# Rework of the per-row step schedule, an earlier b2 term in layer 0, and a later part1 prefetch in pass 3

A Trainium2 kernel in raw Bass, reviewed for correctness before it was run.

## The reference

~~~python
import numpy as np
import jax
import jax.numpy as jnp
def _softmax(x, axis=-1):
    return jax.nn.softmax(x, axis=axis)
def _gelu(x):
    return jax.nn.gelu(x, approximate=True)
def _silu(x):
    return jax.nn.silu(x)
def _sigmoid(x):
    return jax.nn.sigmoid(x)
def _layernorm(x, axis=-1, eps=1e-05):
    m = jnp.mean(x, axis=axis, keepdims=True)
    v = jnp.var(x, axis=axis, keepdims=True)
    return (x - m) / jnp.sqrt(v + eps)
def _scatter_add(tgt, idx, src, axis=0):
    return tgt.at[idx].add(src)
def _segment_sum(src, seg, n):
    return jax.ops.segment_sum(src, seg, n)
kernel_name = 'mk_adj_preln_d2_adj_r2_c83c4f'
def setup_inputs(seed: int=0):
    np.random.seed(seed)
    _w = jnp.asarray
    def _rec_inputs():
        import jax
        import jax.numpy as jnp
        _gk = jax.random.key(seed)
        x = -0.0002928 + 1 * jax.random.normal(jax.random.fold_in(_gk, 1), (4096, 256), jnp.float32)
        _w = (1.0 + jnp.arange(4096, dtype=jnp.float32)) ** (-0.5)
        _w = _w / _w.mean()
        _pij = jnp.clip(0.000976562 * _w[:, None] * _w[None, :], 0.0, 1.0)
        _a = jax.random.uniform(jax.random.fold_in(_gk, 2), (4096, 4096)) < _pij
        _a = jnp.logical_or(_a, jnp.eye(4096, dtype=bool))
        _af = _a.astype(jnp.float32)
        _af = _af * jax.random.uniform(jax.random.fold_in(_gk, 3), (4096, 4096), jnp.float32, 0.05, 1)
        adj = _af
        return (x, adj)
    x, adj = _rec_inputs()
    def _L0_gnn_setup():
        import jax, jax.numpy as jnp
        import numpy as np
        N, IN_F, OUT_F = (4096, 256, 256)
        HID = OUT_F // 2
        key = jax.random.key(seed)
        ks = jax.random.split(key, 6)
        x = jax.random.normal(ks[0], (N, IN_F), dtype=jnp.float32)
        adj = jax.random.uniform(ks[1], (N, N), dtype=jnp.float32)
        W1 = jax.random.normal(ks[2], (HID, IN_F), dtype=jnp.float32) * np.sqrt(2.0 / IN_F)
        b1 = jnp.zeros((HID,), dtype=jnp.float32)
        W2 = jax.random.normal(ks[3], (OUT_F, HID), dtype=jnp.float32) * np.sqrt(2.0 / HID)
        b2 = jnp.zeros((OUT_F,), dtype=jnp.float32)
        return {'x': x, 'adj': adj, 'W1': W1, 'b1': b1, 'W2': W2, 'b2': b2}
    _L0_gnn_all = _L0_gnn_setup()
    _L0_gnn_in = {k: v for k, v in _L0_gnn_all.items() if k in ('W1', 'b1', 'W2', 'b2')}
    del _L0_gnn_all
    def _L1_gnn_setup():
        import jax, jax.numpy as jnp
        import numpy as np
        N = 4096
        DIN = 256
        DOUT = 256
        key = jax.random.key(seed)
        k1, k2, k3 = jax.random.split(key, 3)
        x = jax.random.normal(k1, (N, DIN), dtype=jnp.float32)
        adj = jax.random.uniform(k2, (N, N), dtype=jnp.float32)
        W = jax.random.normal(k3, (DIN, DOUT), dtype=jnp.float32) * (1.0 / np.sqrt(DIN))
        b = jnp.zeros((DOUT,), dtype=jnp.float32)
        return {'x': x, 'adj': adj, 'W': W, 'b': b}
    _L1_gnn_all = _L1_gnn_setup()
    _L1_gnn_in = {k: v for k, v in _L1_gnn_all.items() if k in ('W', 'b')}
    del _L1_gnn_all
    return {'x': x, 'adj': adj, 'L0_gnn_W1': _L0_gnn_in['W1'], 'L0_gnn_b1': _L0_gnn_in['b1'], 'L0_gnn_W2': _L0_gnn_in['W2'], 'L0_gnn_b2': _L0_gnn_in['b2'], 'L1_gnn_W': _L1_gnn_in['W'], 'L1_gnn_b': _L1_gnn_in['b']}
def reference(x, adj, L0_gnn_W1, L0_gnn_b1, L0_gnn_W2, L0_gnn_b2, L1_gnn_W, L1_gnn_b):
    import jax
    import jax.numpy as jnp
    def _L0_gnn_ref(x, adj, W1, b1, W2, b2):
        import jax, jax.numpy as jnp
        import numpy as np
        N, IN_F, OUT_F = (4096, 256, 256)
        HID = OUT_F // 2
        h = x @ W1.T + b1
        h = h @ W2.T + b2
        A = adj + jnp.eye(adj.shape[0], dtype=adj.dtype)
        rowsum = A.sum(axis=1)
        r_inv_sqrt = jnp.power(rowsum, -0.5)
        r_inv_sqrt = jnp.where(jnp.isinf(r_inv_sqrt), 0.0, r_inv_sqrt)
        A = r_inv_sqrt[:, None] * A * r_inv_sqrt[None, :]
        return A.astype(jnp.float32) @ h.astype(jnp.float32)
    def _L1_gnn_ref(x, adj, W, b):
        import jax, jax.numpy as jnp
        import numpy as np
        N = 4096
        DIN = 256
        DOUT = 256
        rowsum = adj.sum(axis=1)
        d_inv_sqrt = jnp.where(rowsum > 0, rowsum ** (-0.5), 0.0)
        normalized_adj = d_inv_sqrt[:, None] * adj * d_inv_sqrt[None, :]
        support = normalized_adj @ x
        out = support @ W + b
        return jax.nn.relu(out)
    h = jnp.maximum(_layernorm(x, axis=-1), 0.0)
    x = x + _L0_gnn_ref(h, adj, L0_gnn_W1, L0_gnn_b1, L0_gnn_W2, L0_gnn_b2)
    h = jnp.maximum(_layernorm(x, axis=-1), 0.0)
    x = x + _L1_gnn_ref(h, adj, L1_gnn_W, L1_gnn_b)
    return x
_drawn_inputs = setup_inputs
def setup_inputs(seed=0):
    import zlib
    import numpy as np
    out = dict(_drawn_inputs(seed))
    spreads = {'L0_gnn_b1': (0.0, 0.1), 'L0_gnn_b2': (0.0, 0.1), 'L1_gnn_b': (0.0, 0.1)}
    factors = {}
    for name, (base, spread) in spreads.items():
        noise = np.random.default_rng([zlib.crc32(name.encode()), seed]).standard_normal(out[name].shape)
        drawn = base * np.exp(spread * noise) if base else spread * noise
        out[name] = jnp.asarray(drawn.astype(out[name].dtype))
    for name, factor in factors.items():
        out[name] = (out[name] * factor).astype(out[name].dtype)
    return out
~~~

## The kernel before

This version passed the check below.

~~~python
from contextlib import ExitStack
import concourse.bass as bass
from concourse import mybir
P = 128
BL = 32
F32 = mybir.dt.float32
F32R = mybir.dt.float32r
ALU = mybir.AluOpType
ACT = mybir.ActivationFunctionType
AX = mybir.AxisListType
LN_EPS = 1e-5
TINY = 1e-30
def is_first(i):
    return isinstance(i, int) and i == 0
def segment(eng, trips, peel, body):
    start = 0
    if peel:
        body(0)
        start = 1
    with eng.Fori(start, trips) as i:
        body(i)
def gnn_kernel(nc, x, adj, W1, b1, W2, b2, W, b, out):
    N, DF = x.shape
    HID = W1.shape[0]
    T = N // P
    KF = DF // P
    G = P // BL
    NG = N // G
    QT = 4
    QW = QT * P
    QC = QT * BL
    NQ = T // QT
    SR = 8
    SQ = SR // QT
    NB = T // SR
    RING = 4
    U4 = 4
    U2 = 2
    UW = HID + 2
    AHEAD = 2
    MINE = RING - 1
    q1, q2, q3, n = [], {}, {}, 0
    for B in range(NB):
        q1.append(n)
        n += SR * SQ * B
    for B in reversed(range(NB)):
        q2[B] = n
        n += SR * (NQ - SQ * B)
    Q2 = q2[NB - 1]
    for B in reversed(range(NB)):
        q3[B] = n
        n += SR * SQ * (B + 1)
    P0 = T - SR
    def m_row(m):
        return m * -1 + (T - 1)
    def steps(late, soon):
        return [(*x, 2) for x in late] + [(*x, 1) for x in soon]
    HEAD = ("evac", "combine", "turn", "copy")
    TAIL = ("project", "finish", "norm", "y", "split")
    USUAL = {
        K: steps(zip(TAIL, late), zip(HEAD, soon)) for K, late, soon in (
            (8, (0, 1, 2, 4, 5), (3, 4, 5, 7)), (6, (0, 1, 1, 3, 4), (3, 3, 4, 5)),
            (4, (1, 1, 2, 3, 3), (2, 2, 3, 3)))}
    USUAL[2] = [("project", 0, 2), ("finish", 0, 2), ("norm", 1, 2), ("evac", 1, 1), ("combine", 1, 1),
                ("turn", 1, 1), ("copy", 1, 1), ("y", 1, 2), ("split", 1, 2)]
    EARLY = {
        K: steps(zip(TAIL, late), zip(HEAD + TAIL, soon)) for K, late, soon in (
            (8, (0, 0, 1, 2, 2), (2, 2, 3, 4, 4, 5, 5, 6, 6)), (6, (0, 0, 0, 1, 1), (1, 1, 2, 2, 3, 3, 3, 4, 4)),
            (4, (0, 0, 0, 0, 0), (0, 0, 1, 1, 1, 1, 1, 2, 2)))}
    FINAL = steps(zip(TAIL, (0,) * 5), zip(HEAD + TAIL, (0,) * 9))
    def quads_of(pas, B):
        if pas == 2:
            return list(range(SQ * B, SQ * (B + 1))) + list(reversed(range(SQ * (B + 1), NQ)))
        return list(reversed(range(SQ * (B + 1))))
    with ExitStack() as ctx:
        def sb(name, shape, dt=F32):
            return ctx.enter_context(nc.sbuf_tensor(name, shape, dt))
        def sem(name):
            return ctx.enter_context(nc.semaphore(name))
        with ExitStack() as early_ctx:
            rows = early_ctx.enter_context(nc.sbuf_tensor("rows", [P, U4, N], F32))
        strips = sb("strips", [P, U2, N])
        Y = sb("Y", [P, T, 2, DF], F32R)
        xs = sb("xs", [P, T, DF])
        U = sb("U", [P, T, 2, UW], F32R)
        part0 = sb("part0", [P, P0, UW])
        tq = sb("tq", [P, RING, QW])
        hi = sb("hi", [P, RING, QW], F32R)
        lo = sb("lo", [P, RING, QW], F32R)
        ident = sb("ident", [P, P])
        ident_r = sb("ident_r", [P, P], F32R)
        W1T = sb("W1T", [P, KF, HID])
        W2T = sb("W2T", [P, DF])
        Wm = sb("Wm", [P, KF, DF])
        b1_all = sb("b1_all", [P, HID])
        b2_all = sb("b2_all", [P, DF])
        b_all = sb("b_all", [P, DF])
        d1 = sb("d1", [P, T])
        d2 = sb("d2", [P, T])
        expo = sb("expo", [P, T])
        sums = sb("sums", [P, U4, G])
        pick = sb("pick", [P, (2 * G - 1) * BL])
        rowsum = sb("rowsum", [P, U2])
        stats = sb("stats", [P, 2, 6])
        mv = sb("mv", [P, 2, 2])
        stats_x = sb("stats_x", [P, T, 6])
        mv_x = sb("mv_x", [P, T, 2])
        ln_x = sb("ln_x", [P, 4, T])
        deg = sb("deg", [P, 4])
        mask = sb("mask", [P, 4])
        rstd = sb("rstd", [P, 4])
        ln_scale = sb("ln_scale", [P, 2])
        ln_bias = sb("ln_bias", [P, 2])
        h = sb("h", [P, 2, DF])
        colT = sb("colT", [P, 2, DF])
        w_in = colT
        ut = sb("ut", [P, 2, UW])
        us = sb("us", [P, 2, UW])
        accb0 = sb("accb0", [P, 2, UW])
        accb1 = sb("accb1", [P, 2, DF])
        agg = sb("agg", [P, 2, DF])
        stage = sb("stage", [P, 2, DF])
        part1 = sb("part1", [P, 2, DF])
        spill = nc.dram_tensor("spill", (P0, P, DF), F32).ap()
        ps = ctx.enter_context(nc.psum_tensor("ps", [P, 8, 512], F32))
        def acc0(k):
            return ps[:, k, :]
        def acc1(k):
            return ps[:, 2 + k, :]
        def sum_bank(k):
            return ps[:, 6 + k, 0:1]
        def fin(k):
            return ps[:, 4 + k, :]
        const_in = sem("const_in")
        x_in = sem("x_in")
        ident_ok = sem("ident_ok")
        ident_r_ok = sem("ident_r_ok")
        wT_ps = sem("wT_ps")
        wT_ok = sem("wT_ok")
        row_in = [sem(f"row_in{i}") for i in range(U4)]
        strip_in = [sem(f"strip_in{i}") for i in range(U2)]
        pick_ok = sem("pick_ok")
        sum_act = sem("sum_act")
        sum_ps = sem("sum_ps")
        sum_ok = sem("sum_ok")
        stats_ok = sem("stats_ok")
        ln_ok = sem("ln_ok")
        h_ok = sem("h_ok")
        hT_ps = sem("hT_ps")
        hT_ok = sem("hT_ok")
        u_ps = sem("u_ps")
        u_read = sem("u_read")
        deg_ok = sem("deg_ok")
        U_ok = sem("U_ok")
        quad_T = sem("quad_T")
        row_T = sem("row_T")
        hi_ok = sem("hi_ok")
        lo_ok = sem("lo_ok")
        lo_pool = sem("lo_pool")
        quad_M = sem("quad_M")
        accb0_ok = sem("accb0_ok")
        accb1_ok = sem("accb1_ok")
        comb0 = sem("comb0")
        comb1 = sem("comb1")
        agg_ok = sem("agg_ok")
        agg_ps = sem("agg_ps")
        aggT_ok = sem("aggT_ok")
        fin_ps = sem("fin_ps")
        fin_read = sem("fin_read")
        Y_ok = sem("Y_ok")
        stage_ok = sem("stage_ok")
        stage_st = [sem(f"stage_st{i}") for i in range(2)]
        part1_in = [sem(f"part1_in{i}") for i in range(2)]
        dve_step = sem("dve_step")
        pool_step = sem("pool_step")
        waited = sem("waited")
        block = ctx.enter_context(nc.Block())
        def wait_apart(eng, s, n):
            eng.wait_ge(s, n)
            eng.sem_inc(waited, 1)
        adj_blocks = adj.rearrange("(g t k) (h c) -> t g h k c", g=G, k=BL, h=G)
        out_rows = out.rearrange("(g t k) f -> t g k f", g=G, k=BL)
        def ring(base, i, rows_of_step, K, local):
            return i * (rows_of_step * K // RING) + (base // RING + local // RING), local % RING
        class Row:
            def __init__(self, pas, B, i, k, m, d):
                back = k < d and is_first(i)
                self.pas, own, m = pas, B + 1 if back else B, m - d
                if own == NB:
                    self.pas, own, m = pas - 1, 0, m + T
                self.m = m
                self.n = (self.pas - 2) * T + m
                self.r = m_row(m)
                self.k = (k - d) % 2
                self.layer0 = self.pas == 2
                self.layer1 = self.pas == 3 or own < NB - 1
                self.part = own > 0 if self.pas == 2 else own < NB - 1
        def due(pas, B, i, k, m, q, K):
            first = is_first(i) and (pas == 2 or B == NB - 1)
            plan = EARLY[K] if first and k == 0 and K > 2 else USUAL[K]
            for step, at, d in plan:
                if at != q or (first and d == 2 and k == 1):
                    continue
                if pas == 2 and B == NB - 1 and is_first(i) and k < d:
                    continue
                yield step, Row(pas, B, i, k, m, d)
        def last_steps():
            for step, _, d in FINAL:
                yield step, Row(3, 0, 1, 0, T, d)
        def run_passes(eng, passes):
            for B in reversed(range(NB)):
                segment(eng, SR // U2, True, passes(2, B))
            for B in reversed(range(NB)):
                segment(eng, SR // U2, B >= NB - 2, passes(3, B))
        n_all = n
        @block.sync
        def _(sp):
            sp.dma_start(w_in[:, 0, :], W1).then_inc(const_in, 16)
            sp.dma_start(w_in[:, 1, :].rearrange("p (k h) -> p k h", k=KF),
                         W2.rearrange("(k p) h -> p k h", p=P)).then_inc(const_in, 16)
            def load_row(r, s):
                for g in range(G):
                    sp.dma_start(rows[:, s, g * NG:(g + 1) * NG], adj_blocks[r, g]).then_inc(row_in[s], 16)
            load_row(0, 0)
            load_row(1, 1)
            x_groups = x.rearrange("(g t k) f -> g k t f", g=G, k=BL)
            for g in range(G):
                sp.dma_start(xs[g * BL:(g + 1) * BL, :, :], x_groups[g]).then_inc(x_in, 16)
            for dst, src, s in ((b1_all, b1, stage_st[0]), (b2_all, b2, stage_st[1]), (b_all, b, const_in)):
                sp.dma_start(dst[:, :], src.rearrange("(a n) -> a n", a=1).to_broadcast([P, src.shape[0]])
                             ).then_inc(s, 16)
            sp.dma_start(Wm[:, :, :], W.rearrange("(k p) f -> p k f", p=P)).then_inc(const_in, 16)
            for s in range(2, U4):
                load_row(s, s)
            def next_rows(transposed):
                def body(i):
                    for s in range(U4):
                        r = U4 * i + s
                        wait_apart(sp, sum_act, 1 + G * (r - U4 + 1))
                        if transposed:
                            wait_apart(sp, row_T, r - U4 - SR + 1)
                        load_row(r, s)
                return body
            with sp.Fori(1, 3) as i:
                next_rows(False)(i)
            with sp.Fori(3, T // U4) as i:
                next_rows(True)(i)
            def load_strip(pas, B, m, k):
                r = m_row(m)
                a, z = (SQ * B * QC, NG) if pas == 2 else (0, SQ * (B + 1) * QC)
                for g in range(G):
                    sp.dma_start(strips[:, k, g * NG + a:g * NG + z],
                                 adj_blocks[r, g][:, :, a:z]).then_inc(strip_in[k], 16)
            def load_part1(m, k):
                wait_apart(sp, agg_ok, T + m - 1)
                sp.dma_start(part1[:, k, :], spill[m_row(m)]).then_inc(part1_in[k], 16)
            def strips_of(pas, B):
                def body(i):
                    for k in range(U2):
                        m = SR * (NB - 1 - B) + U2 * i + k
                        if pas == 2 and isinstance(m, int) and m < U2:
                            wait_apart(sp, sum_act, 1 + G * (T - U4 + k + 1))
                            wait_apart(sp, row_T, P0 - U4 + k + 1)
                        else:
                            wait_apart(sp, row_T, P0 + (pas - 2) * T + m - U2 + 1)
                        load_strip(pas, B, m, k)
                        if pas == 3 and B < NB - 1:
                            load_part1(m, k)
                return body
            for B in reversed(range(NB)):
                segment(sp, SR // U2, B >= NB - 2, strips_of(2, B))
            for B in reversed(range(NB)):
                segment(sp, SR // U2, B == NB - 1, strips_of(3, B))
            for k in range(U2):
                sp.wait_ge(stage_st[k], 16 + 16 * (P0 + T) // 2)
        @block.gpsimd
        def _(pool):
            nc.gpsimd.memset(expo[:, :], -0.5)
            nc.gpsimd.memset(ident[:, :], 0.0).then_inc(pool_step, 1)
            pool.wait_ge(pool_step, 1)
            nc.gpsimd.affine_select(out=ident[:, :], in_=ident[:, :], compare_op=ALU.not_equal, fill=1.0,
                                    base=0, pattern=[[-1, P]], channel_multiplier=1).then_inc(ident_ok, 1)
            pool.wait_ge(ident_ok, 1)
            nc.gpsimd.tensor_copy(ident_r[:, :], ident[:, :]).then_inc(ident_r_ok, 1)
            pool.sem_inc(Y_ok, 2)
            class Steps:
                def __init__(self, n):
                    self.n = n
                def __call__(self, ins):
                    ins.then_inc(pool_step, 1)
                    self.n = self.n + 1
                    wait_apart(pool, pool_step, self.n)
            step = Steps(1)
            pool.wait_ge(stats_ok, T)
            nc.gpsimd.tensor_scalar(ln_x[:, 2, :], mv_x[:, :, 0], -1.0, None, ALU.mult)
            step(nc.gpsimd.tensor_scalar(ln_x[:, 0, :], mv_x[:, :, 1], LN_EPS, None, ALU.add))
            step(nc.gpsimd.tensor_tensor(ln_x[:, 1, :], ln_x[:, 0, :], expo[:, :], ALU.pow))
            nc.gpsimd.tensor_tensor(ln_x[:, 3, :], ln_x[:, 2, :], ln_x[:, 1, :], ALU.mult).then_inc(ln_ok, 1)
            pool.wait_ge(ln_ok, 1)
            pool.sem_inc(ln_ok, 1)
            def lower(g, j):
                if j < MINE:
                    return
                pool.wait_ge(hi_ok, RING * g + j + 1)
                nc.gpsimd.tensor_tensor(lo[:, j, :], tq[:, j, :], hi[:, j, :].bitcast(F32), ALU.subtract
                                        ).then_inc(lo_pool, 1)
            def degrees(r, s):
                step = Steps(3 + STEPS1 * r)
                wait_apart(pool, sum_ok, r + 1)
                nc.gpsimd.tensor_copy(deg[:, 0:1], rowsum[:, s % 2:s % 2 + 1])
                step(nc.gpsimd.tensor_scalar(deg[:, 1:2], rowsum[:, s % 2:s % 2 + 1], 1.0, None, ALU.add))
                nc.gpsimd.tensor_scalar(mask[:, 0:2], deg[:, 0:2], 0.0, None, ALU.is_gt)
                step(nc.gpsimd.tensor_scalar(deg[:, 2:4], deg[:, 0:2], TINY, None, ALU.max))
                step(nc.gpsimd.tensor_tensor(mask[:, 2:4], deg[:, 2:4], expo[:, 0:2], ALU.pow))
                nc.gpsimd.tensor_tensor(d2[:, bass.ds(r, 1)], mask[:, 2:3], mask[:, 0:1], ALU.mult)
                nc.gpsimd.tensor_tensor(d1[:, bass.ds(r, 1)], mask[:, 3:4], mask[:, 1:2], ALU.mult
                                        ).then_inc(deg_ok, 1)
            STEPS1, STEPS2 = 3, 3
            def pass1(B):
                K = SQ * B
                def body(i):
                    for s in range(U4):
                        r = SR * B + U4 * i + s
                        for q in range(max(K, 1)):
                            if q == min(1, max(K, 1) - 1) and not (isinstance(r, int) and r == 0):
                                degrees(r - 1, s - 1)
                            if K:
                                lower(*ring(q1[B], i, U4, K, s * K + q))
                return body
            for B in range(NB):
                segment(pool, SR // U4, B == 0, pass1(B))
            degrees(T - 1, U4 - 1)
            pool.wait_ge(deg_ok, T)
            def after(step_name, row):
                if row.pas == 3:
                    return
                k, m, r = row.k, row.m, row.r
                if step_name == "norm":
                    step = Steps(3 + STEPS1 * T + STEPS2 * m)
                    wait_apart(pool, stats_ok, T + m + 1)
                    step(nc.gpsimd.tensor_scalar(rstd[:, 0:1], mv[:, k, 1:2], LN_EPS, None, ALU.add))
                    step(nc.gpsimd.tensor_tensor(rstd[:, 1:2], rstd[:, 0:1], expo[:, 0:1], ALU.pow))
                    step(nc.gpsimd.tensor_tensor(ln_scale[:, k:k + 1], rstd[:, 1:2], d2[:, bass.ds(r, 1)],
                                                 ALU.mult))
                    nc.gpsimd.tensor_scalar(ln_bias[:, k:k + 1], mv[:, k, 0:1], ln_scale[:, k:k + 1], -1.0,
                                            ALU.mult, ALU.mult).then_inc(ln_ok, 1)
                if step_name == "split":
                    wait_apart(pool, h_ok, T + m + 1)
                    nc.gpsimd.tensor_tensor(Y[:, r, 1, :], h[:, k, :], Y[:, r, 0, :].bitcast(F32),
                                            ALU.subtract).then_inc(Y_ok, 1)
            def passes(pas, B):
                K = len(quads_of(pas, B))
                base = (q2 if pas == 2 else q3)[B]
                def body(i):
                    for k in range(U2):
                        m = SR * (NB - 1 - B) + U2 * i + k
                        for q in range(K):
                            lower(*ring(base, i, U2, K, k * K + q))
                            for step, row in due(pas, B, i, k, m, q, K):
                                after(step, row)
                return body
            run_passes(pool, passes)
        @block.scalar
        def _(act):
            act.sem_inc(sum_act, 1)
            act.wait_ge(wT_ps, 1)
            nc.scalar.activation(W1T[:, :, :].rearrange("p k h -> p (k h)"), ps[:, 0, 0:KF * HID], ACT.Copy)
            nc.scalar.activation(W2T[:, :], ps[:, 1, 0:DF], ACT.Copy).then_inc(wT_ok, 1)
            def upper(g, j):
                act.wait_ge(quad_T, RING * g + j + 1)
                act.wait_ge(quad_M, RING * g + j + 1)
                nc.scalar.activation(hi[:, j, :], tq[:, j, :], ACT.Copy).then_inc(hi_ok, 1)
            def evac0(e, r, k, done):
                act.wait_ge(quad_M, RING + done)
                act.wait_ge(comb0, e + 1)
                nc.scalar.activation(accb0[:, k, :], acc0(k)[:, UW:2 * UW], ACT.Copy,
                                     scale=d1[:, bass.ds(r, 1)]).then_inc(accb0_ok, 1)
            def evac1(f, r, k, done):
                act.wait_ge(quad_M, RING + done)
                act.wait_ge(comb1, f + 1)
                nc.scalar.activation(accb1[:, k, :], acc1(k)[:, DF:2 * DF], ACT.Copy,
                                     scale=d2[:, bass.ds(r, 1)]).then_inc(accb1_ok, 1)
            def pass1(B):
                K = SQ * B
                def body(i):
                    for s in range(U4):
                        r = SR * B + U4 * i + s
                        n0 = q1[B] + (U4 * i + s) * K
                        nc.scalar.activation(h[:, s % 2, :], xs[:, r, :], ACT.Relu,
                                             bias=ln_x[:, 3, bass.ds(r, 1)], scale=ln_x[:, 1, bass.ds(r, 1)]
                                             ).then_inc(h_ok, 1)
                        act.wait_ge(row_in[s], 16 * G * (SR // U4 * B + i + 1))
                        for q in range(max(K, G)):
                            if q < G:
                                act.wait_ge(sum_act, 1 + G * r + q)
                                nc.scalar.activation(
                                    ps[:, 4:6, :].rearrange("p a n -> p (a n)"), rows[:, s, q * NG:(q + 1) * NG],
                                    ACT.Copy, accum_out=sums[:, s, q:q + 1]).then_inc(sum_act, 1)
                            if q < K:
                                upper(*ring(q1[B], i, U4, K, s * K + q))
                            if q == 1:
                                act.wait_ge(hT_ps, r + 1)
                                nc.scalar.activation(colT[:, s % 2, :], ps[:, 2 + s % 2, 0:DF], ACT.Copy
                                                     ).then_inc(hT_ok, 1)
                            if q == G - 1 and B and not (B == 1 and is_first(i) and s == 0):
                                act.wait_ge(deg_ok, r)
                                evac0(r - 1 - SR, r - 1, (s - 1) % 2, n0)
                return body
            act.wait_ge(ln_ok, 2)
            for B in range(NB):
                segment(act, SR // U4, B < 2, pass1(B))
            act.wait_ge(deg_ok, T)
            evac0(P0 - 1, T - 1, 1, Q2)
            def after(step, row, done):
                k, m, r = row.k, row.m, row.r
                if step == "evac":
                    if row.layer0:
                        evac0(P0 + m, r, k, done)
                    if row.layer1:
                        evac1(m - SR if row.pas == 2 else P0 + m, r, k, done)
                if step == "copy":
                    w = HID if row.layer0 else DF
                    act.wait_ge(agg_ps, row.n + 1)
                    nc.scalar.activation(colT[:, k, 0:w], fin(k)[:, 0:w], ACT.Copy).then_inc(aggT_ok, 1)
                    if row.layer0 and row.layer1:
                        wait_apart(act, stage_ok, m - SR + 1)
                        act.dma_start(spill[r], stage[:, k, :]).then_inc(stage_st[k], 16)
                if step == "y" and row.pas == 2:
                    act.wait_ge(ln_ok, 2 + m + 1)
                    act.wait_ge(Y_ok, m + 1)
                    for dst in (h[:, k, :], Y[:, r, 0, :]):
                        last = nc.scalar.activation(dst, xs[:, r, :], ACT.Relu, bias=ln_bias[:, k:k + 1],
                                                    scale=ln_scale[:, k:k + 1])
                    last.then_inc(h_ok, 1)
                if step == "y" and row.pas == 3:
                    wait_apart(act, stage_ok, P0 + m + 1)
                    act.dma_start(out_rows[r], stage[:, k, :]).then_inc(stage_st[k], 16)
            def passes(pas, B):
                K = len(quads_of(pas, B))
                base = (q2 if pas == 2 else q3)[B]
                def body(i):
                    for k in range(U2):
                        m = SR * (NB - 1 - B) + U2 * i + k
                        n0 = base + (U2 * i + k) * K
                        for q in range(K):
                            upper(*ring(base, i, U2, K, k * K + q))
                            for step, row in due(pas, B, i, k, m, q, K):
                                after(step, row, n0)
                return body
            run_passes(act, passes)
            for step, row in last_steps():
                after(step, row, n_all)
        @block.vector
        def _(dve):
            nc.vector.memset(ut[:, :, HID:HID + 1], 1.0).then_inc(dve_step, 1)
            nc.vector.memset(ut[:, :, HID + 1:UW], 0.0).then_inc(dve_step, 1)
            dve.wait_ge(dve_step, 2)
            for s, n in ((lo_ok, MINE), (lo_pool, 1), (comb0, 2), (comb1, 2), (u_read, 2), (fin_read, 2)):
                dve.sem_inc(s, n)
            nc.vector.memset(pick[:, :], 0.0).then_inc(dve_step, 1)
            dve.wait_ge(dve_step, 3)
            dve.wait_ge(ident_ok, 1)
            nc.vector.tensor_reduce(pick[:, (G - 1) * BL:G * BL], ident[:, :].rearrange("p (h k) -> p k h", h=G),
                                    AX.X, ALU.add).then_inc(pick_ok, 1)
            dve.wait_ge(const_in, 64)
            dve.wait_ge(stage_st[0], 16)
            dve.wait_ge(stage_st[1], 16)
            dve.wait_ge(x_in, 16 * G)
            for t in range(T):
                nc.vector.bn_stats(stats_x[:, t, :], xs[:, t, :]).then_inc(dve_step, 1)
            dve.wait_ge(dve_step, 3 + T)
            for t in range(T):
                nc.vector.bn_aggr(mv_x[:, t, :], stats_x[:, t, :]).then_inc(stats_ok, 1)
            STEPS1, STEPS2 = 2, 3
            base1 = 3 + T
            base2 = base1 + STEPS1 * T
            def turn(g, j, src, c):
                if j < MINE:
                    dve.wait_ge(lo_ok, MINE * g + j + 1)
                else:
                    dve.wait_ge(lo_pool, g + 1)
                blocks = src.rearrange("p (g t c) -> p g t c", g=G, c=BL)
                dst = tq[:, j, :].rearrange("p (t g c) -> p g t c", t=QT, g=G)
                nc.vector.transpose(dst, blocks[:, :, c * QT:(c + 1) * QT, :]).then_inc(quad_T, 1)
            def row_free(n):
                dve.wait_ge(quad_T, n)
                dve.sem_inc(row_T, 1)
            def lower(g, j):
                if j >= MINE:
                    return
                dve.wait_ge(hi_ok, RING * g + j + 1)
                nc.vector.tensor_tensor(lo[:, j, :], tq[:, j, :], hi[:, j, :].bitcast(F32),
                                        ALU.subtract).then_inc(lo_ok, 1)
            def combine0(e, r, k, dst):
                dve.wait_ge(accb0_ok, e + 1)
                nc.vector.scalar_tensor_tensor(out=dst, in0=acc0(k)[:, 0:UW], scalar=d1[:, bass.ds(r, 1)],
                                               in1=accb0[:, k, :], op0=ALU.mult, op1=ALU.add
                                               ).then_inc(comb0, 1)
            def combine1(f, r, k, dst):
                dve.wait_ge(accb1_ok, f + 1)
                nc.vector.scalar_tensor_tensor(out=dst, in0=acc1(k)[:, 0:DF], scalar=d2[:, bass.ds(r, 1)],
                                               in1=accb1[:, k, :], op0=ALU.mult, op1=ALU.add
                                               ).then_inc(comb1, 1)
            def make_U(r, k):
                at = base1 + STEPS1 * r
                dve.wait_ge(u_ps, r + 1)
                nc.vector.tensor_tensor(ut[:, k, 0:HID], ps[:, 2 + k, DF:DF + HID], b1_all[:, :], ALU.add
                                        ).then_inc(u_read, 1)
                dve.wait_ge(u_read, 2 + r + 1)
                dve.wait_ge(deg_ok, r + 1)
                nc.vector.tensor_scalar(us[:, k, :], ut[:, k, :], d1[:, bass.ds(r, 1)], None, ALU.mult
                                        ).then_inc(dve_step, 1)
                dve.wait_ge(dve_step, at + 1)
                nc.vector.tensor_copy(U[:, r, 0, :], us[:, k, :]).then_inc(dve_step, 1)
                dve.wait_ge(dve_step, at + 2)
                nc.vector.tensor_tensor(U[:, r, 1, :], us[:, k, :], U[:, r, 0, :].bitcast(F32),
                                        ALU.subtract).then_inc(U_ok, 1)
            def pass1(B):
                K = SQ * B
                def body(i):
                    for s in range(U4):
                        r = SR * B + U4 * i + s
                        n0 = q1[B] + (U4 * i + s) * K
                        def quad(q):
                            return ring(q1[B], i, U4, K, s * K + q)
                        if K:
                            dve.wait_ge(row_in[s], 16 * G * (SR // U4 * B + i + 1))
                        for q in range(min(AHEAD, K)):
                            turn(*quad(q), rows[:, s, :], q)
                        last = max(K, 1) - 1
                        first = isinstance(r, int) and r == 0
                        for q in range(last + 1):
                            if K:
                                lower(*quad(q))
                            if q + AHEAD < K:
                                turn(*quad(q + AHEAD), rows[:, s, :], q + AHEAD)
                            if q == K - 1:
                                row_free(n0 + K)
                            if q == 0 and not first:
                                row_sum(r - 1, s - 1)
                            if q == min(2, last) and not first:
                                make_U(r - 1, (s - 1) % 2)
                            if q == min(3, last) and B and not (B == 1 and is_first(i) and s == 0):
                                combine0(r - 1 - SR, r - 1, (s - 1) % 2, part0[:, r - 1 - SR, :])
                return body
            def row_sum(r, s):
                dve.wait_ge(sum_ps, r + 1)
                nc.vector.tensor_copy(rowsum[:, s % 2:s % 2 + 1], sum_bank(s % 2)).then_inc(sum_ok, 1)
            for B in range(NB):
                segment(dve, SR // U4, B < 2, pass1(B))
            row_sum(T - 1, 1)
            make_U(T - 1, 1)
            combine0(P0 - 1, T - 1, 1, part0[:, P0 - 1, :])
            def after(step, row):
                k, m, r = row.k, row.m, row.r
                if step == "combine" and row.pas == 2:
                    combine0(P0 + m, r, k, us[:, k, :] if row.part else agg[:, k, 0:UW])
                    dve.wait_ge(comb0, 2 + P0 + m + 1)
                    if row.part:
                        nc.vector.tensor_tensor(agg[:, k, 0:UW], us[:, k, :], part0[:, r - SR, :], ALU.add
                                                ).then_inc(agg_ok, 1)
                    else:
                        dve.sem_inc(agg_ok, 1)
                    if row.layer1:
                        wait_stage(m - SR, k)
                        combine1(m - SR, r, k, stage[:, k, :])
                        dve.wait_ge(comb1, 2 + m - SR + 1)
                        dve.sem_inc(stage_ok, 1)
                if step == "combine" and row.pas == 3:
                    combine1(P0 + m, r, k, h[:, k, :] if row.part else agg[:, k, :])
                    dve.wait_ge(comb1, 2 + P0 + m + 1)
                    if row.part:
                        dve.wait_ge(part1_in[k], part1_count(m, k))
                        nc.vector.tensor_tensor(agg[:, k, :], h[:, k, :], part1[:, k, :], ALU.add
                                                ).then_inc(agg_ok, 1)
                    else:
                        dve.sem_inc(agg_ok, 1)
                if step == "finish":
                    dve.wait_ge(fin_ps, row.n + 1)
                    if row.pas == 2:
                        at2 = base2 + STEPS2 * m
                        nc.vector.scalar_tensor_tensor(out=xs[:, r, :], in0=b2_all[:, :],
                                                       scalar=agg[:, k, HID:HID + 1], in1=xs[:, r, :],
                                                       op0=ALU.mult, op1=ALU.add).then_inc(dve_step, 1)
                        dve.wait_ge(dve_step, at2 + 1)
                        nc.vector.tensor_tensor(xs[:, r, :], xs[:, r, :], fin(k)[:, DF:2 * DF], ALU.add
                                                ).then_inc(fin_read, 1)
                        wait_apart(dve, fin_read, 2 + row.n + 1)
                        nc.vector.bn_stats(stats[:, k, :], xs[:, r, :]).then_inc(dve_step, 1)
                        dve.wait_ge(dve_step, at2 + 2)
                        wait_apart(dve, ln_ok, 2 + m - 1)
                        nc.vector.bn_aggr(mv[:, k, :], stats[:, k, :]).then_inc(stats_ok, 1)
                        dve.sem_inc(dve_step, 1)
                    else:
                        wait_stage(P0 + m, k)
                        nc.vector.tensor_tensor(h[:, k, :], fin(k)[:, DF:2 * DF], b_all[:, :], ALU.add
                                                ).then_inc(fin_read, 1)
                        dve.wait_ge(fin_read, 2 + row.n + 1)
                        nc.vector.scalar_tensor_tensor(out=stage[:, k, :], in0=h[:, k, :], scalar=0.0,
                                                       in1=xs[:, r, :], op0=ALU.max, op1=ALU.add
                                                       ).then_inc(stage_ok, 1)
            def wait_stage(f, k):
                dve.wait_ge(stage_st[k], 8 * (f - k) + 16)
            def part1_count(mm, k):
                return 8 * (mm - SR - k) + 16
            def passes(pas, B):
                quads = quads_of(pas, B)
                K = len(quads)
                base = (q2 if pas == 2 else q3)[B]
                def body(i):
                    for k in range(U2):
                        m = SR * (NB - 1 - B) + U2 * i + k
                        n0 = base + (U2 * i + k) * K
                        def quad(q):
                            return ring(base, i, U2, K, k * K + q)
                        uses = (T // 2) * (pas - 2) + (SR // U2) * (NB - 1 - B) + i
                        dve.wait_ge(strip_in[k], 16 * G * (uses + 1))
                        for q in range(min(AHEAD, K)):
                            turn(*quad(q), strips[:, k, :], quads[q])
                        for q in range(K):
                            lower(*quad(q))
                            if q + AHEAD < K:
                                turn(*quad(q + AHEAD), strips[:, k, :], quads[q + AHEAD])
                            if q == K - 1:
                                row_free(n0 + K)
                            for step, row in due(pas, B, i, k, m, q, K):
                                after(step, row)
                return body
            run_passes(dve, passes)
            for step, row in last_steps():
                after(step, row)
        @block.tensor
        def _(pe):
            pe.sem_inc(quad_M, RING)
            pe.wait_ge(ident_ok, 1)
            pe.wait_ge(ident_r_ok, 1)
            pe.wait_ge(pick_ok, 1)
            pe.wait_ge(const_in, 64)
            for f in range(KF):
                nc.tensor.transpose(ps[:, 0, f * P:(f + 1) * P], w_in[:, 0, f * P:(f + 1) * P], ident[:, :])
                last = nc.tensor.transpose(ps[:, 1, f * P:(f + 1) * P], w_in[:, 1, f * P:(f + 1) * P],
                                           ident[:, :])
            last.then_inc(wT_ps, 1)
            pe.wait_ge(wT_ok, 1)
            def multiply(g, slot, c, layers, opens, closes, k, wait_Y=None, wait_U=None):
                if slot < MINE:
                    pe.wait_ge(lo_ok, MINE + MINE * g + slot + 1)
                else:
                    pe.wait_ge(lo_pool, 1 + g + 1)
                if wait_Y is not None:
                    pe.wait_ge(Y_ok, 2 + wait_Y)
                if wait_U is not None:
                    pe.wait_ge(U_ok, wait_U)
                for j in range(QT):
                    t = c * QT + j
                    a_hi = hi[:, slot, j * P:(j + 1) * P]
                    a_lo = lo[:, slot, j * P:(j + 1) * P]
                    for layer in layers:
                        right, w, a = (U, UW, acc0(k)) if layer == 0 else (Y, DF, acc1(k))
                        last = nc.tensor.matmul(a[:, 0:2 * w], a_hi,
                                                right[:, t, :, :].rearrange("p a n -> p (a n)"),
                                                start=opens[layer] and j == 0, stop=False)
                    for layer in layers:
                        right, w, a = (U, UW, acc0(k)) if layer == 0 else (Y, DF, acc1(k))
                        last = nc.tensor.matmul(a[:, 0:w], a_lo, right[:, t, 0, :], start=False,
                                                stop=closes and j == QT - 1)
                last.then_inc(quad_M, 1)
            def pass1(B):
                K = SQ * B
                def body(i):
                    for s in range(U4):
                        r = SR * B + U4 * i + s
                        if not (isinstance(r, int) and r == 0):
                            before(r - 1, s - 1)
                        pe.wait_ge(h_ok, r + 1)
                        pe.wait_ge(u_read, r + 1)
                        for f in range(KF):
                            last = nc.tensor.transpose(ps[:, 2 + s % 2, f * P:(f + 1) * P],
                                                       h[:, s % 2, f * P:(f + 1) * P], ident[:, :])
                        last.then_inc(hT_ps, 1)
                        for q in range(K):
                            if q == 0:
                                pe.wait_ge(comb0, r - SR + 1)
                            multiply(*ring(q1[B], i, U4, K, s * K + q), q, (0,), {0: q == 0}, q == K - 1,
                                     s % 2, wait_U=QT * (q + 1) if is_first(i) else None)
                return body
            def before(r, s):
                pe.wait_ge(hT_ok, r + 1)
                for f in range(KF):
                    last = nc.tensor.matmul(ps[:, 2 + s % 2, DF:DF + HID], colT[:, s % 2, f * P:(f + 1) * P],
                                            W1T[:, f, :], start=f == 0, stop=f == KF - 1)
                last.then_inc(u_ps, 1)
                pe.wait_ge(sum_act, 1 + G * (r + 1))
                for g in range(G):
                    z = (G - 1 - g) * BL
                    last = nc.tensor.matmul(sum_bank(s % 2), pick[:, z:z + P], sums[:, s % U4, g:g + 1],
                                            start=g == 0, stop=g == G - 1)
                last.then_inc(sum_ps, 1)
            for B in range(NB):
                segment(pe, SR // U4, True, pass1(B))
            before(T - 1, U4 - 1)
            pe.wait_ge(U_ok, T)
            def after(step, row):
                k = row.k
                if step == "turn":
                    pe.wait_ge(agg_ok, row.n + 1)
                    pe.wait_ge(fin_read, row.n + 1)
                    for f in range((HID if row.layer0 else DF) // P):
                        last = nc.tensor.transpose(fin(k)[:, f * P:(f + 1) * P],
                                                   agg[:, k, f * P:(f + 1) * P], ident[:, :])
                    last.then_inc(agg_ps, 1)
                if step == "project":
                    pe.wait_ge(aggT_ok, row.n + 1)
                    if row.layer0:
                        last = nc.tensor.matmul(fin(k)[:, DF:2 * DF], colT[:, k, 0:HID], W2T[:, :],
                                                start=True, stop=True)
                    else:
                        for f in range(KF):
                            last = nc.tensor.matmul(fin(k)[:, DF:2 * DF], colT[:, k, f * P:(f + 1) * P],
                                                    Wm[:, f, :], start=f == 0, stop=f == KF - 1)
                    last.then_inc(fin_ps, 1)
            def passes(pas, B):
                quads = quads_of(pas, B)
                K = len(quads)
                base = (q2 if pas == 2 else q3)[B]
                def body(i):
                    for k in range(U2):
                        m = SR * (NB - 1 - B) + U2 * i + k
                        for q, c in enumerate(quads):
                            if pas == 2 and q == 0:
                                pe.wait_ge(comb0, P0 + m + 1)
                                nc.tensor.matmul(acc0(k)[:, 0:2 * UW], ident_r[:, :],
                                                 U[:, m_row(m), :, :].rearrange("p a n -> p (a n)"),
                                                 start=True, stop=False)
                            opens1 = q == (SQ if pas == 2 else 0)
                            layers = (1,) if pas == 3 else (0,) if q < SQ else (0, 1)
                            if opens1 and 1 in layers:
                                pe.wait_ge(comb1, (m - SR if pas == 2 else P0 + m) + 1)
                            multiply(*ring(base, i, U2, K, k * K + q), c, layers, {0: False, 1: opens1}, q == K - 1, k,
                                     wait_Y=T - QT * c if 1 in layers and is_first(i) else None)
                            for step, row in due(pas, B, i, k, m, q, K):
                                after(step, row)
                return body
            run_passes(pe, passes)
            for step, row in last_steps():
                after(step, row)
_INS = ['x', 'adj', 'L0_gnn_W1', 'L0_gnn_b1', 'L0_gnn_W2', 'L0_gnn_b2', 'L1_gnn_W', 'L1_gnn_b']
def kernel(**inputs):
    import numpy as _np
    import concourse.bacc as _bacc
    from concourse import mybir as _mybir
    from concourse.bass_utils import run_bass_kernel_spmd as _run
    nc = _bacc.Bacc("TRN2", target_bir_lowering=False, num_devices=1, dynamic_dma_scratch_size=1024)
    arrays, args = {}, []
    for name in _INS:
        a = _np.ascontiguousarray(inputs[name])
        arrays[f"in_{name}_dram"] = a
        args.append(nc.dram_tensor(f"in_{name}_dram", a.shape, _mybir.dt.from_np(a.dtype), kind="ExternalInput").ap())
    o = nc.dram_tensor("out_0_dram", inputs['x'].shape, _mybir.dt.float32, kind="ExternalOutput").ap()
    gnn_kernel(nc, *args, o)
    r = _run(nc, [arrays], core_ids=[0])
    return r.results[0]["out_0_dram"]
~~~

## The change

The change makes the interleaving of per-row steps with the adjacency quads tunable per pass and per block width, through a table keyed by (pass, K) and a PASS1 table. It takes the `b2` rank-one update of `xs` out of the latency-critical `finish` step and puts it in `combine`, where `agg` is already available, with new semaphores `x_b2` and `x1_stats` in place of `dve_step`. On the sync queue, the load of the spilled layer-1 partial is issued one row later, behind the next strip. A wait on that partial's buffer then no longer delays strip loading.

~~~diff
--- before.py
+++ after.py
@@ -54,21 +54,27 @@
     def m_row(m):
         return m * -1 + (T - 1)
     def steps(late, soon):
         return [(*x, 2) for x in late] + [(*x, 1) for x in soon]
+    def usual(project, finish, norm, y, split, evac, combine, turn, copy):
+        return [("project", project, 2), ("finish", finish, 2), ("norm", norm, 2), ("evac", evac, 1),
+                ("combine", combine, 1), ("turn", turn, 1), ("copy", copy, 1), ("y", y, 2), ("split", split, 2)]
     HEAD = ("evac", "combine", "turn", "copy")
     TAIL = ("project", "finish", "norm", "y", "split")
-    USUAL = {
-        K: steps(zip(TAIL, late), zip(HEAD, soon)) for K, late, soon in (
-            (8, (0, 1, 2, 4, 5), (3, 4, 5, 7)), (6, (0, 1, 1, 3, 4), (3, 3, 4, 5)),
-            (4, (1, 1, 2, 3, 3), (2, 2, 3, 3)))}
-    USUAL[2] = [("project", 0, 2), ("finish", 0, 2), ("norm", 1, 2), ("evac", 1, 1), ("combine", 1, 1),
-                ("turn", 1, 1), ("copy", 1, 1), ("y", 1, 2), ("split", 1, 2)]
+    USUAL = {(2, 2): (0, 0, 1, 1, 1, 1, 1, 1, 1),
+             (2, 4): (1, 2, 2, 3, 3, 1, 2, 2, 3),
+             (2, 6): (0, 1, 1, 3, 4, 3, 3, 4, 5),
+             (2, 8): (0, 1, 2, 4, 5, 3, 4, 5, 7),
+             (3, 8): (0, 1, 2, 4, 5, 3, 4, 5, 7),
+             (3, 6): (0, 1, 1, 3, 4, 3, 3, 4, 5),
+             (3, 4): (1, 2, 2, 3, 3, 1, 2, 2, 3),
+             (3, 2): (0, 0, 1, 1, 1, 1, 1, 1, 1)}
     EARLY = {
         K: steps(zip(TAIL, late), zip(HEAD + TAIL, soon)) for K, late, soon in (
             (8, (0, 0, 1, 2, 2), (2, 2, 3, 4, 4, 5, 5, 6, 6)), (6, (0, 0, 0, 1, 1), (1, 1, 2, 2, 3, 3, 3, 4, 4)),
             (4, (0, 0, 0, 0, 0), (0, 0, 1, 1, 1, 1, 1, 2, 2)))}
     FINAL = steps(zip(TAIL, (0,) * 5), zip(HEAD + TAIL, (0,) * 9))
+    PASS1 = {0: (1, 3, 0, 0, 0, 0), 2: (1, 3, 0, 1, 1, 1), 4: (1, 3, 0, 2, 3, 1), 6: (1, 3, 0, 2, 3, 1)}
     def quads_of(pas, B):
         if pas == 2:
             return list(range(SQ * B, SQ * (B + 1))) + list(reversed(range(SQ * (B + 1), NQ)))
         return list(reversed(range(SQ * (B + 1))))
@@ -171,8 +177,10 @@
         stage_ok = sem("stage_ok")
         stage_st = [sem(f"stage_st{i}") for i in range(2)]
         part1_in = [sem(f"part1_in{i}") for i in range(2)]
         dve_step = sem("dve_step")
+        x_b2 = sem("x_b2")
+        x1_stats = sem("x1_stats")
         pool_step = sem("pool_step")
         waited = sem("waited")
         block = ctx.enter_context(nc.Block())
         def wait_apart(eng, s, n):
@@ -196,9 +204,9 @@
                 self.layer1 = self.pas == 3 or own < NB - 1
                 self.part = own > 0 if self.pas == 2 else own < NB - 1
         def due(pas, B, i, k, m, q, K):
             first = is_first(i) and (pas == 2 or B == NB - 1)
-            plan = EARLY[K] if first and k == 0 and K > 2 else USUAL[K]
+            plan = EARLY[K] if first and k == 0 and K > 2 else usual(*USUAL[pas, K])
             for step, at, d in plan:
                 if at != q or (first and d == 2 and k == 1):
                     continue
                 if pas == 2 and B == NB - 1 and is_first(i) and k < d:
@@ -263,15 +271,16 @@
                             wait_apart(sp, row_T, P0 - U4 + k + 1)
                         else:
                             wait_apart(sp, row_T, P0 + (pas - 2) * T + m - U2 + 1)
                         load_strip(pas, B, m, k)
-                        if pas == 3 and B < NB - 1:
-                            load_part1(m, k)
+                        if pas == 3 and B < NB - 1 and not (B == NB - 2 and is_first(i) and k == 0):
+                            load_part1(m - 1, 1 - k)
                 return body
             for B in reversed(range(NB)):
                 segment(sp, SR // U2, B >= NB - 2, strips_of(2, B))
             for B in reversed(range(NB)):
-                segment(sp, SR // U2, B == NB - 1, strips_of(3, B))
+                segment(sp, SR // U2, B == NB - 2, strips_of(3, B))
+            load_part1(T - 1, 1)
             for k in range(U2):
                 sp.wait_ge(stage_st[k], 16 + 16 * (P0 + T) // 2)
         @block.gpsimd
         def _(pool):
@@ -321,9 +330,9 @@
                 def body(i):
                     for s in range(U4):
                         r = SR * B + U4 * i + s
                         for q in range(max(K, 1)):
-                            if q == min(1, max(K, 1) - 1) and not (isinstance(r, int) and r == 0):
+                            if q == PASS1[K][5] and not (isinstance(r, int) and r == 0):
                                 degrees(r - 1, s - 1)
                             if K:
                                 lower(*ring(q1[B], i, U4, K, s * K + q))
                 return body
@@ -397,13 +406,13 @@
                                     ps[:, 4:6, :].rearrange("p a n -> p (a n)"), rows[:, s, q * NG:(q + 1) * NG],
                                     ACT.Copy, accum_out=sums[:, s, q:q + 1]).then_inc(sum_act, 1)
                             if q < K:
                                 upper(*ring(q1[B], i, U4, K, s * K + q))
-                            if q == 1:
+                            if q == PASS1[K][0]:
                                 act.wait_ge(hT_ps, r + 1)
                                 nc.scalar.activation(colT[:, s % 2, :], ps[:, 2 + s % 2, 0:DF], ACT.Copy
                                                      ).then_inc(hT_ok, 1)
-                            if q == G - 1 and B and not (B == 1 and is_first(i) and s == 0):
+                            if q == PASS1[K][1] and B and not (B == 1 and is_first(i) and s == 0):
                                 act.wait_ge(deg_ok, r)
                                 evac0(r - 1 - SR, r - 1, (s - 1) % 2, n0)
                 return body
             act.wait_ge(ln_ok, 2)
@@ -470,11 +479,10 @@
                 nc.vector.bn_stats(stats_x[:, t, :], xs[:, t, :]).then_inc(dve_step, 1)
             dve.wait_ge(dve_step, 3 + T)
             for t in range(T):
                 nc.vector.bn_aggr(mv_x[:, t, :], stats_x[:, t, :]).then_inc(stats_ok, 1)
-            STEPS1, STEPS2 = 2, 3
+            STEPS1 = 2
             base1 = 3 + T
-            base2 = base1 + STEPS1 * T
             def turn(g, j, src, c):
                 if j < MINE:
                     dve.wait_ge(lo_ok, MINE * g + j + 1)
                 else:
@@ -535,13 +543,13 @@
                             if q + AHEAD < K:
                                 turn(*quad(q + AHEAD), rows[:, s, :], q + AHEAD)
                             if q == K - 1:
                                 row_free(n0 + K)
-                            if q == 0 and not first:
+                            if q == PASS1[K][2] and not first:
                                 row_sum(r - 1, s - 1)
-                            if q == min(2, last) and not first:
+                            if q == PASS1[K][3] and not first:
                                 make_U(r - 1, (s - 1) % 2)
-                            if q == min(3, last) and B and not (B == 1 and is_first(i) and s == 0):
+                            if q == PASS1[K][4] and B and not (B == 1 and is_first(i) and s == 0):
                                 combine0(r - 1 - SR, r - 1, (s - 1) % 2, part0[:, r - 1 - SR, :])
                 return body
             def row_sum(r, s):
                 dve.wait_ge(sum_ps, r + 1)
@@ -565,8 +573,12 @@
                         wait_stage(m - SR, k)
                         combine1(m - SR, r, k, stage[:, k, :])
                         dve.wait_ge(comb1, 2 + m - SR + 1)
                         dve.sem_inc(stage_ok, 1)
+                    dve.wait_ge(agg_ok, row.n + 1)
+                    nc.vector.scalar_tensor_tensor(out=xs[:, r, :], in0=b2_all[:, :],
+                                                   scalar=agg[:, k, HID:HID + 1], in1=xs[:, r, :],
+                                                   op0=ALU.mult, op1=ALU.add).then_inc(x_b2, 1)
                 if step == "combine" and row.pas == 3:
                     combine1(P0 + m, r, k, h[:, k, :] if row.part else agg[:, k, :])
                     dve.wait_ge(comb1, 2 + P0 + m + 1)
                     if row.part:
@@ -575,23 +587,19 @@
                                                 ).then_inc(agg_ok, 1)
                     else:
                         dve.sem_inc(agg_ok, 1)
                 if step == "finish":
+                    if row.pas == 2:
+                        dve.wait_ge(x_b2, m + 1)
                     dve.wait_ge(fin_ps, row.n + 1)
                     if row.pas == 2:
-                        at2 = base2 + STEPS2 * m
-                        nc.vector.scalar_tensor_tensor(out=xs[:, r, :], in0=b2_all[:, :],
-                                                       scalar=agg[:, k, HID:HID + 1], in1=xs[:, r, :],
-                                                       op0=ALU.mult, op1=ALU.add).then_inc(dve_step, 1)
-                        dve.wait_ge(dve_step, at2 + 1)
                         nc.vector.tensor_tensor(xs[:, r, :], xs[:, r, :], fin(k)[:, DF:2 * DF], ALU.add
                                                 ).then_inc(fin_read, 1)
                         wait_apart(dve, fin_read, 2 + row.n + 1)
-                        nc.vector.bn_stats(stats[:, k, :], xs[:, r, :]).then_inc(dve_step, 1)
-                        dve.wait_ge(dve_step, at2 + 2)
+                        nc.vector.bn_stats(stats[:, k, :], xs[:, r, :]).then_inc(x1_stats, 1)
+                        dve.wait_ge(x1_stats, m + 1)
                         wait_apart(dve, ln_ok, 2 + m - 1)
                         nc.vector.bn_aggr(mv[:, k, :], stats[:, k, :]).then_inc(stats_ok, 1)
-                        dve.sem_inc(dve_step, 1)
                     else:
                         wait_stage(P0 + m, k)
                         nc.vector.tensor_tensor(h[:, k, :], fin(k)[:, DF:2 * DF], b_all[:, :], ALU.add
                                                 ).then_inc(fin_read, 1)
~~~

## The check

The check is the build for the chip, then a run in the instruction-level simulator with its race detector on. The run must end, and the outputs must be finite and agree with the reference within bounds. The ways it can end:

A. it passes
B. a data race: two accesses to the same memory (SBUF, PSUM or DRAM) that nothing orders, a PSUM bank conflict among them
C. a semaphore race: a wait that different increments can meet, or an increment or clear that is not ordered with a wait and can change what the wait sees
D. deadlock or hang: instructions wait on each other for ever, whether the build finds the cycle, the simulator stops, or the run times out
E. NaN or inf turns up in an output or on the way
F. wrong values: finite, but they differ from the reference by more than the check allows
G. a read of memory that was never written or still holds another tile's data, or an access out of bounds
H. the build refuses the kernel: no space, an operand or instruction that the hardware rules do not allow, or a check of the builder such as low-precision accumulation
I. the chip stops the program with an error

## The review, before the run

Constants: T=32, SR=8, NB=4, P0=24, RING=4. K is 2,4,6,8 over pass 2 and 8,6,4,2 over pass 3, so all eight `USUAL` keys exist.

**part1 prefetch (least trusted).**
- Rows 8..31 of pass 3 need a partial. Row 8's strip skips the load, strips 9..31 load partials 8..30, and `load_part1(T - 1, 1)` adds row 31. That gives 12 loads per buffer.
- Row 31 waits for 8·(31−8−1)+16 = 192 = 12·16. Row 8 waits for 16. Buffer `1 - k` has the parity of m−1.
- The skip needs an integer `i`, and the peel moved to `B == NB - 2`. Block 3 of pass 3 has no integer test left, so looping from 0 is safe.
- Reuse: the load for row m' waits `agg_ok >= T + m' - 1`, which is the combine of row m'−2, the last reader of that buffer.
- DRAM `spill`: the wait value is unchanged. DVE has met `wait_stage` for all 24 spills by `finish` of pass-3 row 1, well before the combine of row 6 that releases the first load.
- Progress: after strip m, SP waits for combine(m−3), done in slot m−2. Combine(m−1) needs its partial in slot m. No cycle.

**xs and b2.**
- `combine` waits `agg_ok >= row.n + 1`, which covers both the `tensor_tensor` and the `sem_inc` path. It then updates `xs` and increments `x_b2` once per pass-2 row.
- `finish` waits `x_b2 >= m + 1`. Rows 30 and 31, finished inside pass 3, are mapped back to pass 2 by `Row`.
- ACT's pass-1 reads of `xs` precede its `evac0`, and `combine0` waits on `accb0_ok`, so the earlier write is ordered.
- The sum order is the same as before, so the numerics do not change.

**agg.** `combine(m+2)` overwrites `agg[k]` after `finish(m)` in DVE order. `finish(m)` waited `fin_ps`, which follows PE's turn of row m. DVE's scalar read now comes earlier still.

**stats, mv.** `x1_stats` rises once per `bn_stats`, and the wait is m+1. `mv` is still guarded by `ln_ok`. `dve_step` now ends with `make_U`; its base1 and two steps per row agree, and no `base2` use remains.

**Schedule.** (2,8) and (3,8) leave each engine's order unchanged; (2,2) and (3,2) are identical to before. For K=6 only ACT changes: `evac` now precedes `y` at q=3. `evac` needs only row m−1's products and an older combine, neither of which depends on this slot's `y`.

K=4 has real changes; slot m traced:
- ACT: upper 0, upper 1, evac(m−1), upper 2, upper 3, copy(m−1), y(m−2).
- DVE at q=2: finish(m−2), then combine(m−1).
- PE: project(m−2) after q=1, turn(m−1) after q=2.
- Pool: norm(m−2) at q=2, lower in ring slot 3, split(m−2).

`evac` needs row m−1's four quads, all fed in slot m−1. `finish` needs project, whose `aggT_ok` came from copy in slot m−1. `turn` needs combine(m−1) and finish(m−3). `copy` needs turn. `y` needs norm, which needs finish. Pool's slot-3 lower precedes split, so PE's q=3 is not held by `y`. There is no cycle. In pass 3, `part1` and `stage` waits are met from earlier slots or SP.

**EARLY slots.** These still run finish(m−2), combine(m−1), finish(m−1) in that order, so `x_b2` keeps step. The following k=1 slot skips d=2 steps as before.

**PSUM.** fin(k) passes through turn, copy, project, finish, then `fin_read` to the next turn. Row m−1's turn and row m−2's finish use different banks. `evac` reads row m−1's banks while PE writes the other k; `comb0`/`comb1` protect reuse.

**PASS1.** Each entry equals the old min expression: K=2 gives 1,1,1; K=4 and 6 give 2,3,1; evac is at 3; copy is at 1.

**Build.** No new SBUF or PSUM, and only two more semaphores. Two register waits before a dynamic instruction already occur in `evac0`. The moved `scalar_tensor_tensor` keeps its operands.

Chances: A 88%, B 4%, C 2%, D 3%, E 0.5%, F 1%, G 0.5%, H 1%, I 0%.

Forecast: A.

## The result

The version passed the check.

## Why

The run passed. No earlier try and no run with a part left out is shown, so the account below rests on the code, and each slip named is not run.

**The b2 term.** `combine` for a pass-2 row now reads `agg[:, k, HID:HID + 1]`, which the same engine has just written. `dve.wait_ge(agg_ok, row.n + 1)` stands between the two. It covers both paths: with a partial, the `tensor_tensor` itself increments `agg_ok`; without one, `dve.sem_inc(agg_ok, 1)` follows the wait on `comb0`. The Trainium skill's page "VectorE: DVE Perf Modes" says that program order alone does not make such a read safe. `finish` then reads `xs` behind `dve.wait_ge(x_b2, m + 1)`. Without the first wait, a row of block 3, which has a partial and no layer-1 term, would read `agg` in the instruction right after the one that writes it, with no wait between; without a partial, the wait on `comb0` already covers the write. The second wait is the one that names the `xs` write itself.

**Counters.** `x_b2` and `x1_stats` each rise once per pass-2 row, and row m waits for m+1. In the usual plans `finish` of row m−2 comes before `combine` of row m−1 on DVE. In the `EARLY` slot the order is finish(m−2), combine(m−1), finish(m−1), so the count is always there. `dve_step` now ends with `make_U`, whose waits use only `base1`. A wait left on `base2` would have waited for increments that no longer exist.

**part1.** Strip 8 loads no partial, strips 9 to 31 load partials 8 to 30, and `load_part1(T - 1, 1)` adds row 31. That is 12 loads per buffer, or 192, which is what `8 * (mm - SR - k) + 16` gives for row 31. Without the trailing call, buffer 1 would stop at 176 and DVE would wait for ever.

The skip needs an integer `i`, so the peel had to move to `B == NB - 2`. Had it stayed at `B == NB - 1`, `is_first(i)` would be false in block 2. Strip 8 would then ask for row 7, which is `spill[24]` in a tensor of 24 rows.

Reuse of a buffer is held by `wait_apart(sp, agg_ok, T + m - 1)`. Inside `load_part1` its `m` is the row being loaded, so it waits for the combine two rows back, the last reader of that buffer.

**K=4 order.** In slot m, PE runs project(m−2) after quad 1 and turn(m−1) after quad 2. DVE runs finish(m−2) and then combine(m−1) at quad 2. ACT runs copy(m−1) and then y(m−2) at quad 3. Each wait points to an earlier slot or to a step that its producer reaches without needing the waiter. In pass 3, y(m−2) waits for `stage_ok` from finish(m−2). That finish waits for the store of row m−4, which ACT issued in slot m−2.

**PASS1.** Every entry equals the expression it replaces, so pass 1 is unchanged.

The pass does not show whether the new schedule is faster, nor how much margin the race detector found at any one place.

## On a chip

A simulator pass does not measure the gain the schedule aims at; no timing is shown. The Trainium skill's page "PSUM — Partial Sum Buffer" says that a bank collision on the chip ends in an error status and wrong data; by the code, the semaphores `quad_M`, `accb0_ok`, `accb1_ok`, `comb0` and `comb1` order the evacuation and reuse of the accumulator banks, but no chip run is shown.

## The review in hindsight

The review was right. What decided it was counting the new semaphores and the loads per buffer ("12 loads per buffer", 192 against 192), and then tracing the K=4 slot engine by engine, the one place where several engines' order really changed.

Two places were thin. For pass 3 it says that the `part1` and `stage` waits "are met from earlier slots or SP"; its first section had traced `part1`, but the `stage` chain is not spelled out: it goes finish(m−2), store of row m−4, y in slot m−2.

It also never mentions PE's `wait_Y=T - QT * c`, the wait that ties `y` and `split` back to the quads. In pass 2, block 2, slot m=8, the quads are 4, 5, 7, 6. Quad 6 is multiplied at q=3 and needs 8 rows of `Y`; the unchanged `EARLY[4]` issues y(7) and split(7) at q=2, so the wait can be met. The forecast did not suffer.

## What to carry to other kernels

When an update moves to an earlier step on the same engine, check that it waits for the operand just written and that its later reader waits for it; by the skill, program order on VectorE is not enough. When a prefetch shifts by one trip, recount loads per buffer, find the extra load after the loop, and check that the test for the skipped trip still sees a Python integer. When a schedule table changes, expand old and new per engine and trace the slots whose order differs, and also every slot that holds a step whose instructions or waits changed.
